# A change to a kernel

A Trainium2 kernel in raw Bass. Each change is traced through the code before it is run; then its result is given, and at the end why.

## The inputs

The reference program's inputs, by name, type and shape:

~~~text
x: float32 [2, 512, 128]
ctx_1024: float32 [2, 154, 128]
mask_BxSxS2_bk0: bool [2, 512, 154]
L0_xattn_Wq: float32 [128, 128]
L0_xattn_bq: float32 [128]
L0_xattn_Wk: float32 [128, 128]
L0_xattn_bk: float32 [128]
L0_xattn_Wv: float32 [128, 128]
L0_xattn_bv: float32 [128]
L0_xattn_Wo: float32 [128, 128]
L0_xattn_bo: float32 [128]
L0_ffn_gate_w: float32 [8, 128]
L0_ffn_ln_w: float32 [128]
L0_ffn_ln_b: float32 [128]
L0_ffn_fc1s: float32 [8, 512, 128]
L0_ffn_b1s: float32 [8, 512]
L0_ffn_fc2s: float32 [8, 128, 512]
L0_ffn_b2s: float32 [8, 128]
L1_xattn_W_attn: float32 [128, 256]
L1_ffn_Wr: float32 [128, 32]
L1_ffn_br: float32 [32]
L1_ffn_Wg_s: float32 [128, 64]
L1_ffn_bg_s: float32 [64]
L1_ffn_Wu_s: float32 [128, 64]
L1_ffn_bu_s: float32 [64]
L1_ffn_Wd_s: float32 [64, 128]
L1_ffn_bd_s: float32 [128]
L1_ffn_Wg: float32 [32, 128, 64]
L1_ffn_bg: float32 [32, 64]
L1_ffn_Wu: float32 [32, 128, 64]
L1_ffn_bu: float32 [32, 64]
L1_ffn_Wd: float32 [32, 64, 128]
L1_ffn_bd: float32 [32, 128]
~~~

## The kernel

This version passes the check below. Parts that the changes do not touch are left out, as marked.

~~~python
from contextlib import ExitStack
import numpy as np
import concourse.bass as bass
from concourse import mybir
P = 128
D = 128
B, S = 2, 512
T = B * S // P
TB = T // B
SK = 154
HEADS, DH = 16, 8
HH = HEADS // 2
FLAT = HH * SK
NBLK = -(-FLAT // P)
HW = HH * DH
COMBOS = 2 * B
E0, F0 = 8, 512
FT = F0 // P
CAP = B * S // E0
E1, I1, TOP = 32, 64, 8
PAIRS = E1 // 2 + 1
RING = 5
STEPS = [(u, 0) for u in range(3)]
# ... lines 24 to 27 left out
NSTEP = len(STEPS)
LAST = {b: max(k for k in range(NSTEP) if STEPS[k][1] == b) for b in range(B)}
GW = 3 * P + P
REC = GW + 2
EPS = 1e-5
ROUGH_AT = (1, 3, 6, 7)
SECOND_PICKS = {0: (0, 2), 1: (2, 5), 2: (5, T)}
VGROUPS = ((0, 4), (4, 8), (8, NBLK))
SHIFTS = [28, 24, 20, 16, 12, 8, 4, 0]
EXACT = 5
MASKED = -3.0e38
NOSLOT = 200.0
# ... lines 40 to 44 left out
ALU = mybir.AluOpType
ACT = mybir.ActivationFunctionType
AX = mybir.AxisListType
PACK = {}
_at = 0
for _name, _width in (("ident", P), ("headmask", HH), ("vmask", NBLK * HH), ("tri", P), ("group", P),
                      ("iota", P), ("jf", len(SHIFTS)), ("jg", EXACT + 1), ("cand0", 1), ("bo", D), ("bq", 2), ("bk", 2), ("bv", 1),
                      ("ln_w", 1), ("ln_b", 1), ("bd_s", 1), ("b1", E0 * FT), ("esel", E0), ("row", 1)):
    PACK[_name] = (_at, _at + _width)
    _at += _width
NPACK = _at
def build(nc, x_d, ctx2_d, mask_d, watt_d, ind_d, pack_d, rows_d, gate_d, fc1_d, fc2_d, wout_d, wr_d, rec_d,
          bd_d, out_d):
    with ExitStack() as ctx:
        def sb(name, shape, dt=F32):
            return ctx.enter_context(nc.sbuf_tensor(name, shape, dt))
        def sem(name):
            return ctx.enter_context(nc.semaphore(name))
        def lay(base, names, parts=P):
            out, at = [], 0
            for shape in names:
                n = int(np.prod(shape[1:]))
                v = base[0:shape[0], at:at + n]
                ax = "abcd"[:len(shape) - 1]
                if len(shape) > 2:
                    v = v.rearrange(f"p ({' '.join(ax)}) -> p {' '.join(ax)}",
                                    **{a: m for a, m in zip(ax, shape[1:])})
                out.append(v)
                at += n
            assert at <= base.shape[1], (at, base.shape)
            return out
        bank = ctx.enter_context(nc.psum_tensor("bank", [P, 8, 512], F32))
        flat = bank[:, :, :].rearrange("p b c -> p (b c)")
        x = sb("x", [P, T, D])
        ctx2 = sb("ctx2", [P, B, 2 * SK])
        cwa = sb("cwa", [P, B, D])
        cwb = sb("cwb", [SK - P, B, D])
        mask = sb("mask", [P, T, SK], U8)
        keep = sb("keep", [P, T, SK], U8)
        watt = sb("watt", [P, 6, D])
        pack = sb("pack", [P, NPACK])
        rows = sb("rows", [1, E0 * D + E1])
        gate = sb("gate", [P, E0])
        fc2 = sb("fc2", [P, E0, FT, D])
        wout = sb("wout", [P, 2, D])
        wr = sb("wr", [P, E1])
        bd = sb("bd", [2 * E1, D])
        def const(name):
            return pack[:, PACK[name][0]:PACK[name][1]]
        ident = const("ident")
        br_row = rows[0:1, E0 * D:]
        b1 = const("b1").rearrange("p (e f) -> p e f", e=E0)
        arena_a = sb("arena_a", [P, E0 * T * P], F32R)
        qa, qb, ka, kb = lay(arena_a, ([P, 2, S], [P, 2, S], [P, 2, NBLK * P], [P, 2, NBLK * P]))
        pickT, = lay(arena_a, ([P, E0, T * P],))
        hhi, hlo = lay(arena_a, ([P, 2, 512], [P, 2, 512]))
        arena_b = sb("arena_b", [P, T * E0 * P], F32R)
        pick, = lay(arena_b, ([P, T, E0, P],))
        y3hi, y3lo, w3, whi, wlo, bdhi, bdlo = lay(arena_b, (
            [P, T * P], [P, T * P], [2 * E1, T * P], [P, RING, GW], [P, RING, 3 * P], [2 * E1, D], [E1, D]))
        arena_c = sb("arena_c", [P, 8192])
        vraw, vaug, pT = lay(arena_c, ([P, NBLK, D], [P, B, 2, NBLK, P], [P, 3, S]))
        ind = pT[HW:HW + HH, :, :].rearrange("p a b -> p (a b)")[:, 0:NBLK * P]
        ygT, hid, aff, left, wsel, wrow, slotT, sm = lay(arena_c, (
            [P, E0 * P], [P, 2, FT, P], [P, T, E1], [P, T, E1], [P, T, E1],
            [2 * E0, E0 * P], [E0, T * P // 2], [P, T, SK]))
        slotT = slotT.bitcast(BF16)
        screp, = lay(arena_c, ([P, T, E0, P // E0],))
        arena_d = sb("arena_d", [P, E0 * F0])
        fc1, = lay(arena_d, ([P, E0, F0],))
        sil, gu, hh, yT = lay(arena_d, ([P, 2, 512], [P, 2, 512], [P, 2, 512], [P, T * P]))
        pTa, pTb = lay(arena_d, ([P, B, TB * P], [SK - P, B, TB * P]))
        stats = sb("stats", [P, 2, TB, 6])
        mv = sb("mv", [P, 2, TB, 2])
        negmean = sb("negmean", [P, 2, TB])
        shift = sb("shift", [P, 2, TB])
        vareps = sb("vareps", [P, 2, TB])
        rstd = sb("rstd", [P, 2, TB])
        neghalf = sb("neghalf", [P, TB])
        warm = sb("warm", [P, 1])
        onesrow = sb("onesrow", [1, P])
        onesb = sb("onesb", [P, P], BF16)
        trib = sb("trib", [P, P], BF16)
        groupb = sb("groupb", [P, P], BF16)
        xn = sb("xn", [P, T, D])
        xnT = sb("xnT", [P, T * P])
        kT = sb("kT", [P, 2, B, SK])
        arena_e = sb("arena_e", [P, 2 * E0 * D], F32R)
        khi, klo = lay(arena_e, ([P, 2, B, SK], [P, 2, B, SK]))
        ohi, olo = lay(arena_e, ([P, E0, D], [P, E0, D]))
        smax = sb("smax", [P, COMBOS * TB, HH])
        osb = sb("osb", [P, S])
        att = sb("att", [P, S])
        attT = sb("attT", [P, S])
        x1 = sb("x1", [P, T, D])
        y0 = sb("y0", [P, T, D])
        res = sb("res", [P, T, D])
        x2, x3, out = x1, res, x
        gsum = sb("gsum", [P, E0])
        lg = sb("lg", [P, T, E0])
        sc = sb("sc", [P, T, E0])
        small = sb("small", [P, 4, T])
        srep = xnT
        junk = att[:, :].bitcast(BF16)
        count = sb("count", [P, 1])
        okb = sb("okb", [P, 1], BF16)
# ... lines 151 to 171 left out
        rec = sb("rec", [P, 3, REC])
        bias = sb("bias", [P, RING, 2])
        def f32(ap):
            return ap.bitcast(F32)
        L = {n: sem("ld_" + n) for n in ("x0", "x1", "ctx2", "watt", "pack", "rows", "gate", "fc1", "fc2", "mask", "wout", "wr", "bd", "ind")}
# ... lines 177 to 185 left out
        cw_psum cw_ready r1_psum r1_ready o1_psum x3_ready y3_ready y3T_psum y3T_ready y3hi_ready y3lo_ready
        lr_psum aff_ready wsel_ready wT_psum whi_ready w3_ready bdhi_ready bdlo_ready rec_ready0 rec_ready1 rec_ready2 split_ready
        bias_ready gate_psum up_psum upw_psum sil_ready gu_ready hh_ready hhi_ready hlo_ready down_done yT_ready
        warm_done outT_psum out_ready stored dve_chain""".split()
        Z = {n: sem(n) for n in names}
        block = ctx.enter_context(nc.Block())
        def indicators(copy, b, g):
            v = vaug[:, b, g, :, :].rearrange("p i (a h d) -> p i a h d", a=2, h=HH)
            mask_ = const("vmask").rearrange("p (i h) -> p i h", i=NBLK)
            copy(v[:, :, 1 - g], mask_[:, :, :, None].broadcast_to([P, NBLK, HH, DH])).then_inc(Z["ones_ready"], 1)
        @block.sync
        def _(sp):
# ... lines 198 to 206 left out
            sp.dma_start(wr[:, :], wr_d).then_inc(L["wr"], 16)
            sp.dma_start(bd[:, :], bd_d).then_inc(L["bd"], 16)
            for n in range(3):
                sp.dma_start(rec[:, n, :], rec_d[n]).then_inc(Z["rec_ready%d" % n], 16)
# ... lines 211 to 218 left out
        def _(pool):
            rstds = [0]
            def rsqrt(shifts=False):
                rstds[0] += 1
                pool.wait_ge(Z["var_ready"], rstds[0])
                h = (rstds[0] - 1) % 2
                pool.tensor_tensor(rstd[:, h], vareps[:, h], neghalf[:, :], ALU.pow).then_inc(Z["rstd_ready"], 1)
                if shifts:
                    pool.wait_ge(Z["rstd_ready"], rstds[0])
                    pool.tensor_tensor(shift[:, h], negmean[:, h], rstd[:, h], ALU.mult).then_inc(Z["shift_ready"], 1)
# ... lines 229 to 238 left out
            def expand(dst, src, c, rows):
                b, g = c // 2, c % 2
                expansions[0] += 1
                if expansions[0] > 1:
                    pool.wait_ge(Z["expanded"], expansions[0] - 1)
                pool.tensor_tensor(dst[0:rows, c % 2, 0:FLAT].rearrange("p (h k) -> p h k", h=HH),
                                   f32(src[0:rows, g, b, None, :]).broadcast_to([rows, HH, SK]),
                                   const("headmask")[0:rows, :, None].broadcast_to([rows, HH, SK]),
                                   ALU.mult).then_inc(Z["expanded"], 1)
            def values(b):
                pool.wait_ge(Z["vraw_ready"], 3 * (b + 1))
                for g in range(2):
                    v = vaug[:, b, g, :, :].rearrange("p i (a h d) -> p i a h d", a=2, h=HH)
                    pool.tensor_tensor(v[:, :, g], vraw[:, :, g * HW:(g + 1) * HW].rearrange("p i (h d) -> p i h d", h=HH),
                                       vm[:, :, :, None].broadcast_to([P, NBLK, HH, DH]), ALU.mult)\
                        .then_inc(Z["vaug_ready"], 1)
            vm = const("vmask").rearrange("p (i h) -> p i h", i=NBLK)
            pool.wait_ge(Z["klo_ready"], 1)
            expand(kb, klo, 0, HW)
            expand(ka, khi, 1, P)
            expand(kb, klo, 1, HW)
            pool.wait_ge(Z["expanded"], 3)
            values(0)
            rsqrt()
            for g in range(2):
                indicators(pool.tensor_copy, 1, g)
            for c in range(2, COMBOS):
                if c == 2:
                    pool.wait_ge(L["x0"], 16)
                    pool.wait_ge(L["x1"], 16)
                    pool.tensor_tensor(x1[:, :, :], x[:, :, :], const("bo")[:, None, :].broadcast_to([P, T, D]),
                                       ALU.add).then_inc(Z["xbo_ready"], 1)
                pool.wait_ge(Z["score_psum"], (c - 1) * NBLK)
                expand(ka, khi, c, P)
                expand(kb, klo, c, HW)
                if c == 2:
                    values(1)
            pool.wait_ge(L["mask"], 16)
            rsqrt()
            rsqrt()
            rsqrt()
            rsqrt(shifts=True)
            pool.wait_ge(Z["y0_ready"], 2 * TB)
            pool.tensor_tensor(res[:, :, :], x1[:, :, :], y0[:, :, :], ALU.add).then_inc(Z["res_ready"], 1)
            pool.memset(sm[:, :, :], MASKED).then_inc(Z["sm_filled"], 1)
            pool.wait_ge(Z["yhi_ready"], 1)
            pool.tensor_tensor(ylo[:, :, :], xn[:, :, :], f32(yhi[:, :, :]), ALU.subtract).then_inc(Z["ylo_ready"], 1)
            pool.wait_ge(Z["schi_ready"], 1)
            pool.tensor_tensor(schl[:, :, E0:], sc[:, :, :], f32(schl[:, :, 0:E0]), ALU.subtract)\
                .then_inc(Z["sclo_ready"], 1)
            pool.wait_ge(Z["gath_psum"], 2)
            pool.wait_ge(Z["wrow_psum"], 2)
            pool.wait_ge(Z["ylo_ready"], 1)
            pool.wait_ge(L["bd"], 16)
            pool.tensor_copy(bdhi[:, :], bd[:, :]).then_inc(Z["bdhi_ready"], 1)
            pool.wait_ge(Z["bdhi_ready"], 1)
            pool.tensor_tensor(bdlo[:, :], bd[0:E1, :], f32(bdhi[0:E1, :]), ALU.subtract).then_inc(Z["bdlo_ready"], 1)
            pool.wait_ge(Z["bdlo_ready"], 1)
            def split(n):
                r = n % RING
                pool.wait_ge(Z["rec_ready%d" % (n % 3)], 16 * (n // 3 + 1))
                if n >= RING:
                    pool.wait_ge(Z["down_done"], STEPS.index((n - RING, 1)) + 1)
                pool.tensor_copy(whi[:, r, :], rec[:, n % 3, 0:GW]).then_inc(Z["bias_ready"], 1)
                pool.tensor_copy(bias[:, r, :], rec[:, n % 3, GW:REC]).then_inc(Z["bias_ready"], 1)
                pool.wait_ge(Z["bias_ready"], 2 * (n + 1))
                pool.tensor_tensor(wlo[:, r, :], rec[:, n % 3, 0:3 * P], f32(whi[:, r, 0:3 * P]), ALU.subtract)\
                    .then_inc(Z["split_ready"], 1)
            for n in range(RING):
                split(n)
            for _ in ("x2", "x3"):
                rsqrt(shifts=True)
                rsqrt()
            for n in range(RING, PAIRS):
                split(n)
        @block.vector
        def _(dve):
            chain = [0]
            def link(ins):
                chain[0] += 1
                ins.then_inc(Z["dve_chain"], 1)
                dve.wait_ge(Z["dve_chain"], chain[0])
            norms = [0]
            def measure(src, t0):
                h = norms[0] % 2
                norms[0] += 1
                for i in range(TB):
                    ins = dve.bn_stats(stats[:, h, i, :], src[:, t0 + i, :])
                link(ins)
                return aggregate(norms[0])
            def aggregate(n):
                h = (n - 1) % 2
                for i in range(TB):
                    ins = dve.bn_aggr(mv[:, h, i, :], stats[:, h, i, :])
                link(ins)
                dve.tensor_scalar(negmean[:, h], mv[:, h, :, 0], -1.0, None, ALU.mult)
                dve.tensor_scalar_add(vareps[:, h], mv[:, h, :, 1], EPS).then_inc(Z["var_ready"], 1)
                return n
            def center(n, src, dst, t0, done):
                h = (n - 1) % 2
                dve.wait_ge(Z["rstd_ready"], n)
                for i in range(TB):
                    dve.tensor_scalar(dst[:, t0 + i, :], src[:, t0 + i, :], mv[:, h, i, 0:1], rstd[:, h, i:i + 1],
                                      ALU.subtract, ALU.mult).then_inc(Z[done], 1)
            def norm(src, dst, t0, done):
                center(measure(src, t0), src, dst, t0, done)
# ... lines 345 to 349 left out
            dve.wait_ge(Z["khi_ready"], 1)
            dve.tensor_tensor(klo[:, :, :, :], kT[:, :, :, :], f32(khi[:, :, :, :]), ALU.subtract)\
                .then_inc(Z["klo_ready"], 1)
            dve.tensor_tensor(ka[:, 0, 0:FLAT].rearrange("p (h k) -> p h k", h=HH),
# ... lines 354 to 356 left out
            def q_lo(c):
                dve.wait_ge(Z["qhi_ready"], 2 * c + 2)
                dve.scalar_tensor_tensor(qa[HW:P, c % 2, :], bank[HW:P, 6, :], const("bq")[HW:P, c % 2:c % 2 + 1],
                                         f32(qa[HW:P, c % 2, :]), ALU.add, ALU.subtract)\
                    .then_inc(Z["qlo_ready"], 1)
            def maxima(c, i):
                n = c * TB + i
                c0 = 3 * 512 * (i % 2) if c == 0 else 0
                dve.wait_ge(Z["rough_done"], n + 1)
                dve.tensor_reduce(smax[:, n, :], flat[:, c0:c0 + FLAT].rearrange("p (h k) -> p h k", h=HH), AX.X, ALU.max)\
                    .then_inc(Z["max_done"], 1)
            def normalise(c, c0=0, c1=S):
                g = c % 2
                own, other = slice(g * HW, (g + 1) * HW), slice((1 - g) * HW, (2 - g) * HW)
                dve.wait_ge(Z["osb_ready"], c + 1)
                if c >= 2:
                    dve.wait_ge(Z["attT_ready"], 1)
                link(dve.reciprocal(att[own, c0:c1], osb[other, c0:c1]))
                dve.tensor_tensor(att[own, c0:c1], osb[own, c0:c1], att[own, c0:c1], ALU.mult)\
                    .then_inc(Z["att_ready"], 1)
            def residual(b, c0=0, c1=S):
                dve.wait_ge(Z["proj_psum"], b + 1 + (c0 > 0))
                dve.wait_ge(Z["xbo_ready"], 1)
                v = x1[:, b * TB:(b + 1) * TB, :].rearrange("p t d -> p (t d)")[:, c0:c1]
                dve.tensor_tensor(v, bank[:, 4 if c0 else 7, c0:c1], v, ALU.add).then_inc(Z["x1_ready"], 1)
# ... lines 382 to 386 left out
            def logit_bank(b):
                return bank[:, (2, 6)[b], 0:TB * E0].rearrange("p (t e) -> p t e", t=TB)
            def gate_shift(b, n):
# ... lines 390 to 396 left out
                link(dve.tensor_reduce(small[:, 0, ts], lg[:, ts], AX.X, ALU.max))
                dve.tensor_tensor(lg[:, ts], lg[:, ts], small[:, 0, ts, None].broadcast_to([P, TB, E0]), ALU.subtract)\
                    .then_inc(Z["lgsub_ready"], 1)
            def gate_scores(b):
# ... lines 401 to 436 left out
            for a, rows in enumerate((slice(0, HW), slice(HW, P))):
                cs = slice(a * S // 2, (a + 1) * S // 2)
                dve.tensor_tensor(att[HW:P, cs], bank[HW:P, 5, cs], osb[rows, 0:S // 2], ALU.mult)\
                    .then_inc(Z["att_ready"], 1)
            norms[0] += 1
# ... lines 442 to 504 left out
            def picks(g, t):
                n = E0 // 2
                for e in range(g * n, (g + 1) * n):
                    ins = dve.tensor_scalar(pick[:, t, e, :], const("iota"), slot[:, t, e:e + 1], None, ALU.is_equal)
                ins.then_inc(Z["pick_ready"], 1)
            def picks_turned(e):
                for b in range(B):
                    if b and e >= 2:
                        low_out(e - 2)
                    dve.wait_ge(Z["slotb_psum"], 2 * e + b + 1)
                    dve.tensor_scalar(pickT[:, e, b * S:(b + 1) * S], bank[:, 5, :], const("row"), None, ALU.is_equal)\
                        .then_inc(Z["pickT_ready"], 1)
            def slot_scores(g):
                dve.wait_ge(Z["w_psum"], g + 1)
                n = E0 // 2
                dve.tensor_copy(wslot[:, g * n:(g + 1) * n], bank[:, 1, 0:n]).then_inc(Z["w_ready"], 1)
            def low_out(e):
                dve.wait_ge(Z["ohi_ready"], e + 1)
                dve.scalar_tensor_tensor(olo[:, e, :], bank[:, 4, 0:D], wslot[:, e:e + 1], f32(ohi[:, e, :]),
                                         ALU.mult, ALU.subtract).then_inc(Z["olo_ready"], 1)
            for t in range(T):
                picks(0, t)
# ... lines 527 to 575 left out
            def low_input(b):
                cs = slice(b * S, (b + 1) * S)
                dve.wait_ge(Z["y3hi_ready"], b + 1)
                dve.tensor_tensor(y3lo[:, cs], bank[:, 6 + b, :], f32(y3hi[:, cs]), ALU.subtract).then_inc(Z["y3lo_ready"], 1)
            def low_weights(b):
                cs = slice(b * S, (b + 1) * S)
                dve.wait_ge(Z["whi_ready"], b + 1)
                dve.tensor_tensor(w3[E1:2 * E1, cs], bank[0:E1, (4, 7)[b], :], f32(w3[0:E1, cs]), ALU.subtract)\
                    .then_inc(Z["w3_ready"], 1)
            def router(b):
                ts = slice(b * TB, (b + 1) * TB)
# ... lines 587 to 596 left out
                link(dve.reciprocal(wsum[:, 1, ts], wsum[:, 0, ts]))
                dve.tensor_tensor(wsel[:, ts], wsel[:, ts], wsum[:, 1, ts, None].broadcast_to([P, TB, E1]), ALU.mult)\
                    .then_inc(Z["wsel_ready"], 1)
            def gated(k):
                u, b = STEPS[k]
                dve.wait_ge(Z["sil_ready"], k + 1)
                dve.wait_ge(Z["up_psum"], k + 1)
                to = gu if u else hh
                dve.scalar_tensor_tensor(to[:, k % 2, :], bank[:, 2 + k % 2, :], bias[:, u % RING, 1:2], sil[:, k % 2, :],
                                         ALU.add, ALU.mult).then_inc(Z["gu_ready" if u else "hh_ready"], 1)
            def weighted(k):
                if STEPS[k][0]:
                    n = sum(u > 0 for u, _ in STEPS[:k + 1])
                    dve.wait_ge(Z["upw_psum"], n)
                    dve.wait_ge(Z["gu_ready"], n)
                    dve.tensor_tensor(hh[:, k % 2, :], gu[:, k % 2, :], bank[:, 5 - k % 2, :], ALU.mult)\
                        .then_inc(Z["hh_ready"], 1)
            def low_hidden(k):
                dve.wait_ge(Z["hhi_ready"], k + 1)
                dve.tensor_tensor(hlo[:, k % 2, :], hh[:, k % 2, :], f32(hhi[:, k % 2, :]), ALU.subtract)\
                    .then_inc(Z["hlo_ready"], 1)
            low_input(0)
# ... lines 619 to 641 left out
        def _(act):
# ... lines 643 to 652 left out
            def turned(b):
                act.wait_ge(Z["xnT_psum"], b + 1)
                act.copy(xnT[:, b * S:(b + 1) * S], bank[:, 6, :]).then_inc(Z["xnT_ready"], 1)
            def queries(c):
                act.wait_ge(Z["q_psum"], c + 1)
                bq = const("bq")[:, c % 2:c % 2 + 1]
                act.activation(qa[:, c % 2, :], bank[:, 6, :], ACT.Identity, bias=bq).then_inc(Z["qhi_ready"], 1)
                act.activation(qb[0:HW, c % 2, :], bank[0:HW, 6, :], ACT.Identity, bias=bq[0:HW])\
                    .then_inc(Z["qhi_ready"], 1)
            def values(b, r):
                if b and r == 0:
                    act.wait_ge(Z["vaug_ready"], 2 * b)
                i0, i1 = VGROUPS[r]
                act.wait_ge(Z["v_psum"], 3 * b + r + 1)
                act.copy(vraw[:, i0:i1, :].rearrange("p i d -> p (i d)"), bank[:, 6, 0:(i1 - i0) * P])\
                    .then_inc(Z["vraw_ready"], 1)
            def minus_max(c):
                act.wait_ge(Z["mT_psum"], c + 1)
                act.mul(qb[HW:HW + HH, c % 2, :], bank[0:HH, 7, :], -1.0).then_inc(Z["mT_ready"], 1)
            def with_bias(b, c0=0, c1=S):
                act.wait_ge(Z["att_ready"], 2 * (b + 1) + (c0 > 0))
                act.activation(attT[:, c0:c1], att[:, c0:c1], ACT.Identity, bias=const("bv"))\
                    .then_inc(Z["attT_ready"], 1)
            def outputs(c):
                act.wait_ge(Z["o_psum"], c + 1)
                if c:
                    act.wait_ge(Z["att_ready"], c)
                act.copy(osb[:, :], bank[:, 5, :]).then_inc(Z["osb_ready"], 1)
            def center(src, dst, t0, h, times, done):
                act.wait_ge(Z["shift_ready"], times)
                for i in range(TB):
                    act.activation(dst[:, t0 + i, :], src[:, t0 + i, :], ACT.Identity, bias=shift[:, h, i:i + 1],
                                   scale=rstd[:, h, i:i + 1]).then_inc(Z[done], 1)
            def gate_input(b):
                act.wait_ge(Z["x1T_psum"], b + 1)
                act.copy(xnT[:, b * S:(b + 1) * S], bank[:, b, :]).then_inc(Z["x1T_ready"], 1)
            def gate_exp(b):
                act.wait_ge(Z["lgsub_ready"], b + 1)
                v = lg[:, b * TB:(b + 1) * TB, :]
                act.activation(v, v, ACT.Exp).then_inc(Z["lgexp_ready"], 1)
            def gate_rows(b):
                act.wait_ge(Z["srep_psum"], b + 1)
                act.copy(srep[:, b * S:(b + 1) * S], bank[:, 3 + b, :]).then_inc(Z["srep_ready"], 1)
            turned(0)
            queries(0)
            act.wait_ge(L["ind"], 16)
            act.wait_ge(Z["pad_zero"], 2)
            for n in range(2):
                act.copy(kb[HW:HW + HH, n, :], ind).then_inc(Z["kb_ind"], 1)
            for g in range(2):
                indicators(act.copy, 0, g)
            for r in range(3):
                values(0, r)
# ... lines 706 to 738 left out
            for a, rows in enumerate((slice(0, HW), slice(HW, P))):
                act.copy(osb[rows, 0:S // 2], bank[0:HW, 5, a * S // 2:(a + 1) * S // 2]).then_inc(Z["osb_ready"], 1)
            gate_rows(0)
            for c0, c1 in ((0, S // 2), (S // 2, S)):
# ... lines 743 to 746 left out
            act.wait_ge(Z["cw_psum"], 1)
            act.copy(cwa[:, :, :].rearrange("p b d -> p (b d)"), bank[:, 0, 0:B * D])
            act.copy(cwb[:, :, :].rearrange("p b d -> p (b d)"), bank[0:SK - P, 0, B * D:2 * B * D])\
                .then_inc(Z["cw_ready"], 1)
            center(y0, xn, TB, 1, 1, "yh1_ready")
            act.wait_ge(Z["yh_ready"], TB)
            act.wait_ge(Z["yh1_ready"], TB)
            act.copy(yhi[:, :, :], xn[:, :, :]).then_inc(Z["yhi_ready"], 1)
            act.wait_ge(Z["sc_ready"], 2)
            act.copy(schl[:, :, 0:E0], sc[:, :, :]).then_inc(Z["schi_ready"], 1)
            act.copy(esel[:, :].rearrange("p (e j) -> p e j", e=E0), ident[0:E0, 0:E0, None].broadcast_to([E0, E0, P]))\
                .then_inc(Z["esel_ready"], 1)
            act.wait_ge(Z["warm_done"], 1)
            act.activation(warm[:, :], neghalf[:, 0:1], ACT.Gelu_apprx_tanh).then_inc(Z["warm_done"], 1)
            for b in range(B):
                act.wait_ge(Z["slotT_psum"], b + 1)
                act.copy(slotT[:, b * S:(b + 1) * S], bank[0:E0, 6 + b, :]).then_inc(Z["slotT_ready"], 1)
            def gathered(g):
                cs = slice(g * S, (g + 1) * S)
                act.wait_ge(Z["gath_psum"], g + 1)
                act.activation(ygT[:, cs], bank[:, 0, :], ACT.Identity, bias=const("ln_b"), scale=const("ln_w"))\
                    .then_inc(Z["ygT_ready"], 1)
            def gathered_scores(g):
                cs = slice(g * S, (g + 1) * S)
                act.wait_ge(Z["wrow_psum"], g + 1)
                act.copy(wrow[:, cs], bank[0:2 * E0, 1, :]).then_inc(Z["wrow_ready"], 1)
            def high_out(e):
                act.wait_ge(Z["fc2_psum"], e + 1)
                act.wait_ge(Z["w_ready"], 1 + 2 * e // E0)
                act.activation(ohi[:, e, :], bank[:, 4, 0:D], ACT.Copy, scale=wslot[:, e:e + 1])\
                    .then_inc(Z["ohi_ready"], 1)
# ... lines 778 to 781 left out
                act.wait_ge(Z["fc1_psum"], e + 1)
                for f in range(FT):
                    act.activation(hid[:, e % 2, f, :], bank[:, 2 + e % 2, f * P:(f + 1) * P], ACT.Gelu_apprx_tanh,
                                   bias=b1[:, e, f:f + 1]).then_inc(Z["hid_ready"], 1)
                if e == 0:
                    gathered_scores(0)
                if e == 3:
                    gathered(1)
                    gathered_scores(1)
            high_out(E0 - 2)
            high_out(E0 - 1)
            for b in range(B):
                act.wait_ge(Z["scat_psum"], b + 1)
                act.copy(xnT[:, b * S:(b + 1) * S], bank[:, 6 + b, :]).then_inc(Z["scT_ready"], 1)
            center(x2, xn, 0, 0, 2, "y2a_ready")
            for b in range(B):
                act.wait_ge(Z["y2T_psum"], b + 1)
                act.copy(xnT[:, b * S:(b + 1) * S], bank[:, 6 + b, :]).then_inc(Z["y2T_ready"], 1)
            def exponents(b, i0, i1):
                act.wait_ge(Z["negmax_ready"], b + 1)
                for t in range(b * TB + i0, b * TB + i1):
                    act.activation(sm[:, t, :], sm[:, t, :], ACT.Exp, bias=negmax[:, t:t + 1],
                                   accum_out=ssum[:, t:t + 1]).then_inc(Z["p1_ready"], 1)
            def turned_exponents(b):
                act.wait_ge(Z["p1T_psum"], b + 1)
                act.copy(pTa[:, b, :], bank[:, b, :]).then_inc(Z["p1T_ready"], 1)
                act.copy(pTb[:, b, :], bank[0:SK - P, 3 + 2 * b, :]).then_inc(Z["p1T_ready"], 1)
            exponents(0, 0, TB)
            exponents(1, 0, 1)
            turned_exponents(0)
            exponents(1, 1, TB)
            turned_exponents(1)
            act.wait_ge(Z["warm_done"], 2)
            act.activation(warm[:, :], neghalf[:, 0:1], ACT.Sigmoid).then_inc(Z["warm_done"], 1)
            center(x3, y0, 0, 0, 3, "y3a_ready")
            def router_input(b):
                act.wait_ge(Z["y3T_psum"], b + 1)
                act.copy(xnT[:, b * S:(b + 1) * S], bank[:, 6 + b, :]).then_inc(Z["y3T_ready"], 1)
                act.copy(y3hi[:, b * S:(b + 1) * S], bank[:, 6 + b, :]).then_inc(Z["y3hi_ready"], 1)
            def affinities(b):
                act.wait_ge(Z["lr_psum"], b + 1)
                act.activation(aff[:, b * TB:(b + 1) * TB, :].rearrange("p t e -> p (t e)"),
                               bank[:, (5, 7)[b], 0:TB * E1], ACT.Sigmoid).then_inc(Z["aff_ready"], 1)
            def high_weights(b):
                act.wait_ge(Z["wT_psum"], b + 1)
                act.copy(w3[0:E1, b * S:(b + 1) * S], bank[0:E1, (4, 7)[b], :]).then_inc(Z["whi_ready"], 1)
            def silu(k):
                if k >= 2:
                    act.wait_ge(Z["hh_ready"], k - 1)
                act.wait_ge(Z["gate_psum"], k + 1)
                act.activation(sil[:, k % 2, :], bank[:, k % 2, :], ACT.Silu, bias=bias[:, STEPS[k][0] % RING, 0:1])\
                    .then_inc(Z["sil_ready"], 1)
            def high_hidden(k):
                act.wait_ge(Z["hh_ready"], k + 1)
                if k >= 2:
                    act.wait_ge(Z["down_done"], k - 1)
                act.copy(hhi[:, k % 2, :], hh[:, k % 2, :]).then_inc(Z["hhi_ready"], 1)
            def result(b):
                act.wait_ge(Z["down_done"], LAST[b] + 1)
                act.activation(yT[:, b * S:(b + 1) * S], bank[:, 6 + b, :], ACT.Identity, bias=const("bd_s"))\
                    .then_inc(Z["yT_ready"], 1)
            router_input(0)
            affinities(0)
            silu(0)
            router_input(1)
            high_hidden(0)
            silu(1)
            high_weights(0)
            affinities(1)
            for k in range(2, NSTEP):
                silu(k)
                high_hidden(k - 1)
                if k == 4:
                    high_weights(1)
            result(0)
            high_hidden(NSTEP - 1)
            result(1)
        @block.tensor
        def _(pe):
            def turn(dst, src, n=P):
                return pe.transpose(dst, src, ident[0:n, 0:n])
            free6 = [None]
            def take6(sem_, count):
                if free6[0]:
                    pe.wait_ge(*free6[0])
                free6[0] = (sem_, count)
            pe.wait_ge(L["ctx2"], 16)
            pe.wait_ge(L["watt"], 16)
            for g in range(2):
                pe.matmul(bank[:, 3 + g, 0:B * SK], watt[:, 2 + g, :], ctx2[:, :, 0:SK], start=True, stop=True)\
                    .then_inc(Z["k_psum"], 1)
            pe.wait_ge(L["pack"], 16)
            def turned(b):
                take6(Z["xnT_ready"], b + 1)
                pe.wait_ge(Z["xn_ready"], TB * (b + 1))
                for i in range(TB):
                    ins = turn(bank[:, 6, i * P:(i + 1) * P], xn[:, b * TB + i, :])
                ins.then_inc(Z["xnT_psum"], 1)
            def queries(c):
                b, g = c // 2, c % 2
                take6(Z["qlo_ready"], c + 1)
                pe.wait_ge(Z["xnT_ready"], b + 1)
                pe.matmul(bank[:, 6, :], watt[:, g, :], xnT[:, b * S:(b + 1) * S], start=True, stop=True)\
                    .then_inc(Z["q_psum"], 1)
            def values(b, r):
                take6(Z["vraw_ready"], 3 * b + r + 1)
                i0, i1 = VGROUPS[r]
                for i in range(i0, i1):
                    o = (P * i) % SK
                    ins = pe.matmul(bank[:, 6, (i - i0) * D:(i - i0 + 1) * D], ctx2[:, b, o:o + P], watt[:, 4, :],
                                    start=True, stop=True)
                ins.then_inc(Z["v_psum"], 1)
# ... lines 894 to 924 left out
            def scores(c, i):
# ... lines 926 to 935 left out
                cols = slice(i * P, (i + 1) * P)
                pe.matmul(bank[:, 3 + n % 2, :], ka[:, c % 2, cols], qa[:, c % 2, :], start=True, stop=False)
                pe.matmul(bank[:, 3 + n % 2, :], kb[0:HW + HH, c % 2, cols], qb[0:HW + HH, c % 2, :],
                          start=False, stop=True).then_inc(Z["score_psum"], 1)
            def attend(c, i):
                b, g, n = c // 2, c % 2, c * NBLK + i
# ... lines 942 to 950 left out
            def project(b):
                pe.wait_ge(Z["mT_ready"], 3 + b)
                for i in range(TB):
                    half = b and i >= TB // 2
                    pe.wait_ge(Z["attT_ready"], b + 1 + half)
                    ins = pe.matmul(bank[:, 4 if half else 7, i * P:(i + 1) * P], attT[:, i * P:(i + 1) * P],
                                    watt[:, 5, :], start=True, stop=True)
                    if i == TB - 1 or (b and i == TB // 2 - 1):
                        ins.then_inc(Z["proj_psum"], 1)
            def gate_turn(b):
                for i in range(TB):
                    pe.wait_ge(Z["x1_ready"], 1 if b == 0 else 2 + 2 * i // TB)
                    ins = turn(bank[:, b, i * P:(i + 1) * P], x1[:, b * TB + i, :])
                ins.then_inc(Z["x1T_psum"], 1)
            def logits(b):
                pe.wait_ge(L["gate"], 16)
                pe.wait_ge(Z["x1T_ready"], b + 1)
                for i in range(TB):
                    t = b * TB + i
                    ins = pe.matmul(bank[:, (2, 6)[b], i * E0:(i + 1) * E0], xnT[:, t * P:(t + 1) * P], gate[:, :],
                                    start=True, stop=True)
                ins.then_inc(Z["logit_psum"], 1)
            def score_rows(b):
                pe.wait_ge(Z["screp_ready"], b + 1)
                for i in range(TB):
                    ins = turn(bank[:, 3 + b, i * P:(i + 1) * P], screp[:, b * TB + i].rearrange("p e j -> p (e j)"))
                ins.then_inc(Z["srep_psum"], 1)
# ... lines 978 to 1036 left out
            pe.matmul(bank[:, 6, 0:2 * T * E0], trib[:, :], gteq[:, :, :, :].rearrange("p k t e -> p (k t e)"),
                      start=True, stop=False)
            for t in range(T - 1):
                n = T - 1 - t
                for k in range(2):
                    pe.matmul(pv[:, k, t + 1:, :], onesb[:, :], gteq[:, k, t, None, :].broadcast_to([P, n, E0]),
                              start=False, stop=(t == T - 2 and k == 1))
            for t in range(T):
                ins = pe.matmul(bank[:, 7, 0:E0], onesb[:, :], gteq[:, 0, t, :], start=(t == 0), stop=(t == T - 1))
# ... lines 1046 to 1056 left out
            def gather(g, t0, t1):
                n = E0 // 2
                if g and t0 == 0 and t1:
                    pe.wait_ge(Z["ygT_ready"], g)
                for t in range(t0, t1):
                    pe.wait_ge(Z["pick_ready"], T * g + t + 1)
                    to = pick[:, t, g * n:(g + 1) * n, :].rearrange("p e s -> p (e s)")
                    pe.matmul(bank[:, 0, :], yhi[:, t, :], to, start=(t == 0), stop=False)
                    ins = pe.matmul(bank[:, 0, :], ylo[:, t, :], to, start=False, stop=(t == T - 1))
                    if t == T - 1:
                        ins.then_inc(Z["gath_psum"], 1)
            def gather_scores(g):
                n = E0 // 2
                if g:
                    pe.wait_ge(Z["w_ready"], g)
                for t in range(T):
                    ins = pe.matmul(bank[0:2 * E0, 1, :], schl[:, t, :],
                                    pick[:, t, g * n:(g + 1) * n, :].rearrange("p e s -> p (e s)"),
                                    start=(t == 0), stop=(t == T - 1))
                ins.then_inc(Z["wrow_psum"], 1)
            def slot_scores(g):
                n = E0 // 2
                pe.wait_ge(Z["wrow_ready"], g + 1)
                for j in range(n):
                    e = g * n + j
                    ins = pe.matmul(bank[:, 1, j:j + 1], wrow[:, e * P:(e + 1) * P],
                                    const("esel")[0:2 * E0, e:e + 1], start=True, stop=True)
                ins.then_inc(Z["w_psum"], 1)
            def slots_of(e, b):
                pe.wait_ge(Z["slotT_ready"], b + 1)
                pe.wait_ge(Z["esel_ready"], 1)
                if e or b:
                    pe.wait_ge(Z["pickT_ready"], 2 * e + b)
                pe.matmul(bank[:, 5, :], esel[:, e * P:(e + 1) * P], slotT[:, b * S:(b + 1) * S],
                          start=True, stop=True).then_inc(Z["slotb_psum"], 1)
            def first_layer(e):
                pe.wait_ge(Z["ygT_ready"], 1 + 2 * e // E0)
                if e >= 2:
                    pe.wait_ge(Z["hid_ready"], FT * (e - 1))
                for f in range(FT):
                    ins = pe.matmul(bank[:, 2 + e % 2, f * P:(f + 1) * P], fc1[:, e, f * P:(f + 1) * P],
                                    ygT[:, e * P:(e + 1) * P], start=True, stop=True)
                ins.then_inc(Z["fc1_psum"], 1)
            def second_layer(e):
                pe.wait_ge(Z["hid_ready"], FT * (e + 1))
                if e:
                    pe.wait_ge(Z["olo_ready"], e)
                pe.matmul(bank[:, 4, 0:D], onesrow[:, :], rows[0:1, e * D:(e + 1) * D], start=True, stop=False)
                for f in range(FT):
                    ins = pe.matmul(bank[:, 4, 0:D], hid[:, e % 2, f, :], fc2[:, e, f, :], start=False,
                                    stop=(f == FT - 1))
                ins.then_inc(Z["fc2_psum"], 1)
            def scatter(e):
                pe.wait_ge(Z["olo_ready"], e + 1)
                pe.wait_ge(Z["pickT_ready"], 2 * (e + 1))
                for b in range(B):
                    cs = slice(b * S, (b + 1) * S)
                    pe.matmul(bank[:, 6 + b, :], ohi[:, e, :], pickT[:, e, cs], start=(e == 0), stop=False)
                    ins = pe.matmul(bank[:, 6 + b, :], olo[:, e, :], pickT[:, e, cs], start=False, stop=(e == E0 - 1))
                    if e == E0 - 1:
                        ins.then_inc(Z["scat_psum"], 1)
# ... lines 1118 to 1141 left out
            def inputs_turned(b):
                for i in range(TB):
                    pe.wait_ge(Z["y2_ready" if b else "y2a_ready"], i + 1)
                    ins = turn(bank[:, 6 + b, i * P:(i + 1) * P], xn[:, b * TB + i, :])
                ins.then_inc(Z["y2T_psum"], 1)
            def cross_scores(b):
                pe.wait_ge(Z["y2T_ready"], b + 1)
                for i in range(TB):
                    d = bank[:, 2 + 2 * b, i * SK:(i + 1) * SK] if i < 3 else bank[:, 3 + 2 * b, 0:SK]
                    ins = pe.matmul(d, xnT[:, tile(b, i)], ctx2[:, b, 0:SK], start=True, stop=True)
                ins.then_inc(Z["s1_psum"], 1)
            def own_part(b):
                for i in range(TB):
                    ins = pe.matmul(bank[:, 6 + b, i * P:(i + 1) * P], xnT[:, tile(b, i)], wout[:, 1, :],
                                    start=True, stop=True)
                ins.then_inc(Z["r1_psum"], 1)
            def exponents_turned(b):
                for i in range(TB):
                    pe.wait_ge(Z["p1_ready"], TB * b + i + 1)
                    turn(bank[:, b, i * P:(i + 1) * P], sm[:, b * TB + i, 0:P])
                    ins = turn(bank[0:SK - P, 3 + 2 * b, i * P:(i + 1) * P], sm[:, b * TB + i, P:SK])
                ins.then_inc(Z["p1T_psum"], 1)
            def context_part(b):
                pe.wait_ge(Z["p1T_ready"], 2 * (b + 1))
                for i in range(TB):
                    d = bank[:, 2 + 2 * b, i * P:(i + 1) * P]
                    pe.matmul(d, pTa[:, b, i * P:(i + 1) * P], cwa[:, b, :], start=True, stop=False)
                    ins = pe.matmul(d, pTb[:, b, i * P:(i + 1) * P], cwb[:, b, :], start=False, stop=True)
                ins.then_inc(Z["o1_psum"], 1)
            def ffn_input_turned(b):
                for i in range(TB):
                    pe.wait_ge(Z["y3_ready" if b else "y3a_ready"], i + 1)
                    ins = turn(bank[:, 6 + b, i * P:(i + 1) * P], y0[:, b * TB + i, :])
                ins.then_inc(Z["y3T_psum"], 1)
            def router_logits(b):
                pe.wait_ge(Z["y3T_ready"], b + 1)
                if b:
                    pe.wait_ge(Z["y3lo_ready"], b + 1)
                d = bank[:, (5, 7)[b], 0:TB * E1]
                pe.matmul(d, onesrow[:, :], br_row[:, None, :].broadcast_to([1, TB, E1]), start=True, stop=False)
                for i in range(TB):
                    ins = pe.matmul(d[:, i * E1:(i + 1) * E1], xnT[:, tile(b, i)], wr[:, :], start=False, stop=(i == TB - 1))
                ins.then_inc(Z["lr_psum"], 1)
            def router_turned(b):
                pe.wait_ge(Z["wsel_ready"], b + 1)
                for i in range(TB):
                    ins = turn(bank[0:E1, (4, 7)[b], i * P:(i + 1) * P], wsel[:, b * TB + i, :])
                ins.then_inc(Z["wT_psum"], 1)
            def gate_and_up(k):
                u, b = STEPS[k]
                r = u % RING
                if b == 0:
                    pe.wait_ge(Z["split_ready"], u + 1)
                if k >= 2:
                    pe.wait_ge(Z["hh_ready"], k - 1)
                if u == 0:
                    pe.wait_ge(Z["y3hi_ready"], b + 1)
                cs = slice(b * S, (b + 1) * S)
                for j in range(2):
                    w = slice(j * P, (j + 1) * P)
                    d = bank[:, 2 * j + k % 2, :]
                    pe.matmul(d, whi[:, r, w], y3hi[:, cs], start=True, stop=False)
                    pe.matmul(d, wlo[:, r, w], y3hi[:, cs], start=False, stop=False)
                    if u == 0 and j == 0:
                        pe.wait_ge(Z["y3lo_ready"], b + 1)
                    ins = pe.matmul(d, whi[:, r, w], y3lo[:, cs], start=False, stop=True)
                    ins.then_inc(Z["up_psum" if j else "gate_psum"], 1)
            def router_weights(k):
                u, b = STEPS[k]
                if u:
                    if u == 1 or k == 1:
                        pe.wait_ge(Z["w3_ready"], b + 1)
                    pe.matmul(bank[:, 5 - k % 2, :], whi[0:2 * E1, u % RING, 3 * P:GW], w3[:, b * S:(b + 1) * S],
                              start=True, stop=True).then_inc(Z["upw_psum"], 1)
            def down_bias(b):
                cs = slice(b * S, (b + 1) * S)
                pe.wait_ge(Z["w3_ready"], b + 1)
                pe.wait_ge(Z["bdlo_ready"], 1)
                pe.matmul(bank[:, 6 + b, :], bdhi[:, :], w3[0:2 * E1, cs], start=(b == 1), stop=False,
                          skip_group_check=True)
                pe.matmul(bank[:, 6 + b, :], bdlo[:, :], w3[0:E1, cs], start=False, stop=False,
                          skip_group_check=True)
            def down(k):
                u, b = STEPS[k]
                r = u % RING
                pe.wait_ge(Z["hhi_ready"], k + 1)
                w = slice(2 * P, 3 * P)
                d = bank[:, 6 + b, :]
                pe.matmul(d, whi[:, r, w], hhi[:, k % 2, :], start=(k == 0), stop=False, skip_group_check=True)
                pe.matmul(d, wlo[:, r, w], hhi[:, k % 2, :], start=False, stop=False, skip_group_check=True)
                pe.wait_ge(Z["hlo_ready"], k + 1)
                pe.matmul(d, whi[:, r, w], hlo[:, k % 2, :], start=False, stop=(k == LAST[b]), skip_group_check=True)\
                    .then_inc(Z["down_done"], 1)
            def result_turned(b):
                pe.wait_ge(Z["yT_ready"], b + 1)
                for i in range(TB):
                    c = (b * TB + i) * P
                    ins = turn(bank[:, 6 + b, i * P:(i + 1) * P], yT[:, c:c + P])
                ins.then_inc(Z["outT_psum"], 1)
            inputs_turned(0)
            cross_scores(0)
            inputs_turned(1)
            cross_scores(1)
            own_part(0)
            own_part(1)
            exponents_turned(0)
            pe.wait_ge(Z["cw_ready"], 1)
            context_part(0)
            exponents_turned(1)
            context_part(1)
            ffn_input_turned(0)
            router_logits(0)
            gate_and_up(0)
            ffn_input_turned(1)
            gate_and_up(1)
            router_turned(0)
            down(0)
            router_logits(1)
            gate_and_up(2)
            router_weights(1)
            down_bias(0)
            router_weights(2)
            for k in range(3, NSTEP):
                if k == 5:
                    router_turned(1)
                gate_and_up(k)
                if k == 5:
# ... lines 1269 to 1275 left out
def constants():
    p = np.arange(P)
    c = {"ident": np.eye(P)}
    c["headmask"] = (p[:, None] % (HH * DH) // DH == np.arange(HH)).astype(np.float32)
    pair = P * np.arange(NBLK)[None, :, None] + p[:, None, None]
    c["vmask"] = (pair // SK == np.arange(HH)).astype(np.float32).reshape(P, NBLK * HH)
    c["tri"] = (p[:, None] < p[None, :]).astype(np.float32)
    c["group"] = (p[:, None] // 16 == p[None, :] // 16).astype(np.float32)
    c["esel"] = (p[:, None] % E0 == np.arange(E0)).astype(np.float32)
    c["row"] = p[:, None]
    c["iota"] = np.broadcast_to(p[None, :], (P, P))
    j = (p % 16).astype(np.float64)
    jf = np.zeros((P, len(SHIFTS)))
    for k in range(len(SHIFTS) - 1):
        jf[:, k] = j * 2.0 ** SHIFTS[k + 1] - 2.0 ** SHIFTS[k]
    c["jf"] = jf
    jg = np.zeros((P, EXACT + 1))
    for k in range(1, EXACT + 1):
        jg[:, k] = -j * 2.0 ** SHIFTS[k] + (jf[:, k] if k < EXACT else 0)
    c["jg"] = jg
    c["cand0"] = (np.minimum(p % 16, 4).astype(np.int64) << SHIFTS[0]).astype(np.int32).view(np.float32)[:, None]
    sel = np.zeros((PAIRS, P, P), np.float32)
    for q in range(1, PAIRS):
        for h in range(2):
            e = 2 * (q - 1) + h
            sel[q, e, h * I1:(h + 1) * I1] = 1
            sel[q, E1 + e, h * I1:(h + 1) * I1] = 1
    return {k: np.ascontiguousarray(v, dtype=np.float32) for k, v in c.items()}, sel
def kernel(**inputs):
    import concourse.bacc as bacc
    from concourse.bass_utils import run_bass_kernel_spmd as run
    i = {k: np.asarray(v) for k, v in inputs.items()}
    consts, sel = constants()
    col = lambda v: v.reshape(-1, 1)
    ctx = i["ctx_1024"]
    ctxT = ctx.transpose(2, 0, 1)
    twice = lambda v, g: np.concatenate([v[g * HW:(g + 1) * HW]] * 2)
    ind = (np.arange(NBLK * P)[None, :] // SK == np.arange(HH)[:, None]).astype(np.float32)
    vectors = {"bq": np.stack([twice(i["L0_xattn_bq"], g) for g in range(2)], axis=1),
               "bk": np.stack([twice(i["L0_xattn_bk"], g) for g in range(2)], axis=1),
               "bo": np.broadcast_to(i["L0_xattn_bo"], (P, D)), "bv": col(i["L0_xattn_bv"]),
               "ln_w": col(i["L0_ffn_ln_w"]), "ln_b": col(i["L0_ffn_ln_b"]), "bd_s": col(i["L1_ffn_bd_s"]),
               "b1": i["L0_ffn_b1s"].reshape(E0, FT, P).transpose(2, 0, 1).reshape(P, E0 * FT)}
    parts = {**consts, **vectors}
    rec = np.zeros((PAIRS, P, REC), np.float32)
    rec[:, :, 3 * P:GW] = sel
    rec[0, :, 0:I1] = i["L1_ffn_Wg_s"]
    rec[0, :, P:P + I1] = i["L1_ffn_Wu_s"]
    rec[0, 0:I1, 2 * P:3 * P] = i["L1_ffn_Wd_s"]
    rec[0, 0:I1, GW] = i["L1_ffn_bg_s"]
    rec[0, 0:I1, GW + 1] = i["L1_ffn_bu_s"]
    n = PAIRS - 1
    rec[1:, :, 0:P] = i["L1_ffn_Wg"].reshape(n, 2, D, I1).transpose(0, 2, 1, 3).reshape(n, D, P)
    rec[1:, :, P:2 * P] = i["L1_ffn_Wu"].reshape(n, 2, D, I1).transpose(0, 2, 1, 3).reshape(n, D, P)
    rec[1:, :, 2 * P:3 * P] = i["L1_ffn_Wd"].reshape(n, P, D)
    rec[1:, :, GW] = i["L1_ffn_bg"].reshape(n, P)
    rec[1:, :, GW + 1] = i["L1_ffn_bu"].reshape(n, P)
    arrays = {
        "x": i["x"].reshape(T, P, D).transpose(1, 0, 2),
        "ctx2": np.concatenate([ctxT, ctxT], axis=2),
        "mask": i["mask_BxSxS2_bk0"].reshape(T, P, SK).transpose(1, 0, 2),
        "watt": np.stack([twice(i["L0_xattn_W" + n], g).T for n in "qk" for g in range(2)]
                         + [i["L0_xattn_Wv"].T, i["L0_xattn_Wo"].T], axis=1),
        "ind": ind,
        "pack": np.concatenate([parts[n] for n in PACK], axis=1),
        "rows": np.concatenate([i["L0_ffn_b2s"].reshape(-1), i["L1_ffn_br"]])[None, :],
        "gate": i["L0_ffn_gate_w"].T,
        "fc1": i["L0_ffn_fc1s"].transpose(2, 0, 1),
        "fc2": i["L0_ffn_fc2s"].reshape(E0, D, FT, P).transpose(3, 0, 2, 1),
        "wout": i["L1_xattn_W_attn"].reshape(D, 2, D).transpose(2, 1, 0),
        "wr": i["L1_ffn_Wr"],
        "rec": rec,
        "bd": np.concatenate([i["L1_ffn_bd"]] * 2),
    }
    nc = bacc.Bacc("TRN2", target_bir_lowering=False, num_devices=1)
    arrays = {f"in_{k}": np.ascontiguousarray(v) for k, v in arrays.items()}
    args = [nc.dram_tensor(k, v.shape, mybir.dt.from_np(v.dtype), kind="ExternalInput").ap()
            for k, v in arrays.items()]
    out = nc.dram_tensor("out_0", (P, T, D), F32, kind="ExternalOutput").ap()
    build(nc, *args, out)
    r = run(nc, [arrays], core_ids=[0])
    return r.results[0]["out_0"].transpose(1, 0, 2).reshape(B, S, D)
~~~

## The check

Each version is built for the chip and then run in the instruction-level simulator with its race detector on. The run must end, and the outputs must be finite and agree with the reference within bounds. A version can fail by a data race, a semaphore race, a deadlock, NaN or inf, wrong values, a read of memory that it has not written, or a refusal by the build. The simulator fills memory that was never written with NaN and refuses most reads of bytes that still belong to an earlier tile.

## Change 1, to the kernel above

~~~diff
--- before.py
+++ after.py
@@ -88,7 +88,7 @@
         fc2 = sb("fc2", [P, E0, FT, D])
         wout = sb("wout", [P, 2, D])
         wr = sb("wr", [P, E1])
-        bd = sb("bd", [2 * E1, D])
+        bd = sb("bd", [3 * E1, D])
         def const(name):
             return pack[:, PACK[name][0]:PACK[name][1]]
         ident = const("ident")
@@ -100,8 +100,8 @@
         hhi, hlo = lay(arena_a, ([P, 2, 512], [P, 2, 512]))
         arena_b = sb("arena_b", [P, T * E0 * P], F32R)
         pick, = lay(arena_b, ([P, T, E0, P],))
-        y3hi, y3lo, w3, whi, wlo, bdhi, bdlo = lay(arena_b, (
-            [P, T * P], [P, T * P], [2 * E1, T * P], [P, RING, GW], [P, RING, 3 * P], [2 * E1, D], [E1, D]))
+        y3hi, y3lo, w3, whi, wlo, bd3 = lay(arena_b, (
+            [P, T * P], [P, T * P], [3 * E1, T * P], [P, RING, GW], [P, RING, 3 * P], [3 * E1, D]))
         arena_c = sb("arena_c", [P, 8192])
         vraw, vaug, pT = lay(arena_c, ([P, NBLK, D], [P, B, 2, NBLK, P], [P, 3, S]))
         ind = pT[HW:HW + HH, :, :].rearrange("p a b -> p (a b)")[:, 0:NBLK * P]
@@ -290,9 +290,10 @@
             pool.wait_ge(Z["wrow_psum"], 2)
             pool.wait_ge(Z["ylo_ready"], 1)
             pool.wait_ge(L["bd"], 16)
-            pool.tensor_copy(bdhi[:, :], bd[:, :]).then_inc(Z["bdhi_ready"], 1)
+            pool.tensor_copy(bd3[:, :], bd[:, :]).then_inc(Z["bdhi_ready"], 1)
             pool.wait_ge(Z["bdhi_ready"], 1)
-            pool.tensor_tensor(bdlo[:, :], bd[0:E1, :], f32(bdhi[0:E1, :]), ALU.subtract).then_inc(Z["bdlo_ready"], 1)
+            pool.tensor_tensor(bd3[2 * E1:3 * E1, :], bd[2 * E1:3 * E1, :], f32(bd3[2 * E1:3 * E1, :]), ALU.subtract)\
+                .then_inc(Z["bdlo_ready"], 1)
             pool.wait_ge(Z["bdlo_ready"], 1)
             def split(n):
                 r = n % RING
@@ -825,6 +826,8 @@
             def high_weights(b):
                 act.wait_ge(Z["wT_psum"], b + 1)
                 act.copy(w3[0:E1, b * S:(b + 1) * S], bank[0:E1, (4, 7)[b], :]).then_inc(Z["whi_ready"], 1)
+                act.wait_ge(Z["whi_ready"], b + 1)
+                act.copy(w3[2 * E1:3 * E1, b * S:(b + 1) * S], f32(w3[0:E1, b * S:(b + 1) * S])).then_inc(Z["w3_ready"], 1)
             def silu(k):
                 if k >= 2:
                     act.wait_ge(Z["hh_ready"], k - 1)
@@ -1210,16 +1213,14 @@
                 u, b = STEPS[k]
                 if u:
                     if u == 1 or k == 1:
-                        pe.wait_ge(Z["w3_ready"], b + 1)
-                    pe.matmul(bank[:, 5 - k % 2, :], whi[0:2 * E1, u % RING, 3 * P:GW], w3[:, b * S:(b + 1) * S],
+                        pe.wait_ge(Z["w3_ready"], 2 * (b + 1))
+                    pe.matmul(bank[:, 5 - k % 2, :], whi[0:3 * E1, u % RING, 3 * P:GW], w3[:, b * S:(b + 1) * S],
                               start=True, stop=True).then_inc(Z["upw_psum"], 1)
             def down_bias(b):
                 cs = slice(b * S, (b + 1) * S)
-                pe.wait_ge(Z["w3_ready"], b + 1)
+                pe.wait_ge(Z["w3_ready"], 2 * (b + 1))
                 pe.wait_ge(Z["bdlo_ready"], 1)
-                pe.matmul(bank[:, 6 + b, :], bdhi[:, :], w3[0:2 * E1, cs], start=(b == 1), stop=False,
-                          skip_group_check=True)
-                pe.matmul(bank[:, 6 + b, :], bdlo[:, :], w3[0:E1, cs], start=False, stop=False,
+                pe.matmul(bank[:, 6 + b, :], bd3[:, :], w3[:, cs], start=(b == 1), stop=False,
                           skip_group_check=True)
             def down(k):
                 u, b = STEPS[k]
@@ -1345,7 +1346,7 @@
         "wout": i["L1_xattn_W_attn"].reshape(D, 2, D).transpose(2, 1, 0),
         "wr": i["L1_ffn_Wr"],
         "rec": rec,
-        "bd": np.concatenate([i["L1_ffn_bd"]] * 2),
+        "bd": np.concatenate([i["L1_ffn_bd"]] * 3),
     }
     nc = bacc.Bacc("TRN2", target_bir_lowering=False, num_devices=1)
     arrays = {f"in_{k}": np.ascontiguousarray(v) for k, v in arrays.items()}
~~~

### Trace

1. Hunks in order.
 - `bd` grows from `[2 * E1, D]` to `[3 * E1, D]`: 64 to 96 partitions, 512 bytes per partition in both.
 - The `arena_b` layout: `w3` becomes 96 partitions, and `bdhi`/`bdlo` become one `bd3` of `[96, 128]`.
 - Pool: the copy fills `bd3[0:96]`, and the subtract writes `bd3[64:96]` in place. Semaphores `bdhi_ready`, `bdlo_ready`.
 - ACT `high_weights`: adds a wait on `whi_ready` and a copy `w3[0:32]` to `w3[64:96]` that increments `w3_ready`.
 - PE `router_weights`: wait doubled, contraction 96 instead of 64.
 - PE `down_bias`: wait doubled, two matmuls become one of contraction 96, banks 6 and 7.
 - Host: `bd` is three copies of `L1_ffn_bd`.

2. Layout of `arena_b`, in elements per partition. The capacity is T*E0*P = 8*8*128 = 8192. `y3hi` is 0 to 1024, `y3lo` to 2048, `w3` to 3072, `whi` takes 5*512 and ends at 5632, `wlo` takes 5*384 and ends at 7552, `bd3` ends at 7680. The old total was 7808. No earlier view moves, because partition counts do not enter `at += n`. The `lay` assert holds.

3. Does `bd3` overwrite bytes of `pick` that are still read? Columns 7552 to 7680 lie in `pick` at t=7, e=3. Pool first executes `pool.wait_ge(Z["gath_psum"], 2)` and `pool.wait_ge(Z["wrow_psum"], 2)`. Those are incremented by the last `gather` matmul and the last `gather_scores` matmul of each group, so both read streams of `pick` have ended. MATMULs complete in program order, so the t=7 increment covers earlier t. The newly covered partitions 64 to 95 hold the same `pick` columns, so the same waits cover them.

4. The new bytes `w3[64:96]`, columns 2048 to 3071, also alias `pick`. The writer is ACT in `high_weights(b)`. By then ACT has passed `act.wait_ge(Z["scat_psum"], b + 1)` for both b. The last scatter matmuls, which increment `scat_psum`, come after the gathers in PE's program: `scatter` needs `olo_ready`, which descends from `ygT` and so from `gath_psum`. For scores, `high_out` waits `w_ready`, which follows `wrow_psum`. DVE's earlier writes to `pick` precede the matmuls that consumed them, through `pick_ready`. Closed.

5. Does Pool see its own data? `tensor_copy(bd3[:, :], bd[:, :])` increments `bdhi_ready`; Pool waits for 1. Then the subtract reads `bd[64:96]` and `f32(bd3[64:96])` and writes `bd3[64:96]`. Partitions of both inputs and the output coincide, so each Q7 core reads its own rows, elementwise at identical addresses. The input is SBUF only, legal for GpSimd. `bd[64:96]` comes from the DMA, guarded by `L["bd"]` at 16. The DRAM tensor takes its shape from the array: three times 32 rows, 96 by 128, matching the SBUF tile. The result is hi, hi, lo, with the lo row block equal to bd minus its rounded form.

6. The added ACT copy. Its source `f32(w3[0:32, cs])` was written by the instruction just before on the same engine, and same-engine program order is not proof of visibility. The added line `act.wait_ge(Z["whi_ready"], b + 1)` asks for exactly that write: only `high_weights` increments `whi_ready` among the printed lines, so value 1 is b=0 and value 2 is b=1. Operand legality: one SBUF input at partition 0, output at partition 64, 32 partitions each. The shift from 0 to 64 matches the lane freedom used in `qb[HW:HW + HH...]` from `bank[0:HH...]`; both starts are quadrant boundaries. The output dtype is F32R and the source is already rounded, so the copy preserves the value.

7. Does that copy collide with DVE? `low_weights(b)` waits `whi_ready >= b + 1`, then reads bank (4,7)[b] and `w3[0:32]` and writes `w3[32:64]`. ACT meanwhile reads `w3[0:32]` and writes `w3[64:96]`. Reads share, writes are disjoint by partition. The new copy does not touch PSUM, so no extra bank access arises beside DVE's bank read.

8. `w3_ready` now has two incrementing engines. Can a wait for 2 be met by the wrong pair? Increments: ACT b=0, DVE b=0, ACT b=1, DVE b=1.
 - First trip: STEPS[1] is (1, 0), so `router_weights(1)` waits 2*(0+1) = 2, and `down_bias(0)` waits 2.
 - ACT b=1 needs `wT_psum` 2, from `router_turned(1)`, which PE issues at `k == 5`, after both waits have passed. DVE b=1 needs `whi_ready` 2, which comes from that same ACT stage.
 - So at the time of the wait only the two b=0 increments can exist, in either order, and both are needed.
 - For b=1 the wait is 4, the total of all four. No subset suffices.

9. PSUM reuse behind these waits. `router_weights(1)` writes bank 5 - 1 = 4, the bank `router_turned(0)` filled. The readers are ACT's `whi` copy and DVE's `low_weights(0)`. Value 2 requires DVE's increment and ACT's copy, itself issued after `whi_ready` 1, so both reads of bank 4 are complete. For b=1, value 4 covers bank 7 the same way before `down_bias(1)` starts it.

10. Could the doubled wait hang? The ACT copy for b=0 depends only on ACT's preceding copy. In the ACT sequence `high_weights(0)` follows `silu(1)`; the old chain already required PE to wait for `high_weights(0)` through DVE. The same holds at `if k == 4: high_weights(1)`: the old `w3_ready` 2 needed its `whi_ready`. The added instruction comes before ACT's next blocking wait, so no new edge closes a cycle. The printed sequences do not show the DVE tail that calls `low_weights`, but its waits are unaltered.

11. Values in `down_bias`. bd3 = [hi; hi; lo], w3 = [whi; wlo; whi]. The product is hi*whi + hi*wlo + lo*whi, the three terms the old pair computed. Flags: b=0 has start False onto bank 6, which `down(0)` opened with `start=(k == 0)`; b=1 starts bank 7. The removed second matmul had neither start nor a semaphore, and the surviving one keeps the first's start. Its `bdlo_ready` wait covers rows 0 to 63 too, since Pool waited `bdhi_ready` before the subtract.

12. Values in `router_weights`. Stationary `whi[0:96, r, 384:512]` has `sel` ones only in rows e and 32 + e, at most 63. Rows 64 to 95 are zero, written by the record DMA and the full-width `tensor_copy` in `split`. They multiply `w3[64:96]`, which must be finite. The wait for 2 includes the ACT copy that writes it, and b=1's first router step with u=1 waits for 4. Zero times a finite value leaves the result unchanged. Contraction sizes agree at 96 on both operands, starting at partition 0, inside the array's 128 rows; the output is 128 by 512 fp32, one bank.

13. Left-out lines: part of `router`, the DVE tail and the PE tail, and lines 1269 to 1275, are not printed. Nothing printed depends on a changed name there.

14. Weighing. No fault was found. The riskiest new access is the PE read of `w3[64:96]`, closed by `pe.wait_ge(Z["w3_ready"], 2 * (b + 1))` together with the late `router_turned(1)`, which keeps b=1 increments out of the first count. The forecast is that the version passes, with small residue for the unprinted calls.

Verdict before the run: it passes the check (chance of passing: 91 in 100).

### Result

The version passed the check. It also gave the right result on a Trainium2 chip.

## Why change 1 passed

A near version failed with a data race:

~~~text
PsumBankConflict: PSUM bank conflict (core 0): DVE READ(bank) and the earlier Activation READ(bank) both use PSUM bank 4, partitions 0-31, and nothing orders them: the earlier instruction is Activation instruction #176 and engine DVE is only synchronized with Activation instructions through #175.
Prior Instruction I-1488 : ACT TensorCopy out=[dt.float32r@arena_b_set+526336:[[8192, 32], [1, 512]]] in=[dt.float32@bank_set+2048:[[4096, 32], [1, 512]]]  update:S[w3_ready]++1
[cut]
~~~

From that version to this one:

~~~diff
--- before.py
+++ after.py
@@ -827,5 +827,6 @@
                 act.wait_ge(Z["wT_psum"], b + 1)
                 act.copy(w3[0:E1, b * S:(b + 1) * S], bank[0:E1, (4, 7)[b], :]).then_inc(Z["whi_ready"], 1)
-                act.copy(w3[2 * E1:3 * E1, b * S:(b + 1) * S], bank[0:E1, (4, 7)[b], :]).then_inc(Z["w3_ready"], 1)
+                act.wait_ge(Z["whi_ready"], b + 1)
+                act.copy(w3[2 * E1:3 * E1, b * S:(b + 1) * S], f32(w3[0:E1, b * S:(b + 1) * S])).then_inc(Z["w3_ready"], 1)
             def silu(k):
                 if k >= 2:
~~~

The weakest place is the extra ACT copy in `high_weights`. DVE's `low_weights(b)` waits only for `whi_ready >= b + 1`, the increment of the first ACT copy, and then reads `bank[0:E1, (4, 7)[b], :]`. A second ACT read of that bank after it in `high_weights`, with no further wait, would have nothing ordering it against DVE.

The near version had such a read: its second copy took `bank[0:E1, (4, 7)[b], :]` again and incremented `w3_ready`. The message names that pair, DVE READ against ACT I-1488, both on bank 4, partitions 0-31, with DVE synchronized only through #175 while the copy is #176. The deciding rule comes from the message and from the Trainium skill's page "PSUM — Partial Sum Buffer": two engines must not access one bank and quadrant together, two reads included.

Here the second copy reads `f32(w3[0:E1, b * S:(b + 1) * S])` in SBUF, so ACT's last read of the bank in `high_weights` is the one DVE waits for. The new source needs its producer finished, and `act.wait_ge(Z["whi_ready"], b + 1)` gives that.

PE's wait of `2 * (b + 1)` covers both writers of `w3`. It counts soundly because `router_turned(1)` comes at `k == 5`, after the waits for 2, so no b=1 increment can stand in.

The trace in hindsight. The forecast was right. Step 7 decided it: the new copy does not touch PSUM beside DVE's bank read, which is what the near version's message turns on. Step 6 closed the source read through `whi_ready`, and steps 8 and 9 closed the doubled count and the reuse of banks 4 and 7. Recounted: `bd3` spans 7552 to 7680, `pick` at t=7, e=3 starts at 7168 + 384 = 7552, and `sel` rows reach at most 63. Step 13 left the unprinted DVE and PE tails open; the simulator and chip runs settle that they gave no failure in those runs.

To carry over. When a copy out of PSUM is added after one whose semaphore releases another engine to the same bank, check that the added copy reads elsewhere or is itself ordered, two reads included. When a second engine joins a counted semaphore, check that no later increment can fill an earlier wait.
